# Earlier variance and first LayerNorm of the two leading pieces inside the attention phase, with the first hidden-state transpose moved one step forward

A Trainium2 kernel in raw Bass, reviewed for correctness before it was run.

## The reference

~~~python
import numpy as np
import jax
import jax.numpy as jnp
def _softmax(x, axis=-1):
    return jax.nn.softmax(x, axis=axis)
def _gelu(x):
    return jax.nn.gelu(x, approximate=True)
def _silu(x):
    return jax.nn.silu(x)
def _sigmoid(x):
    return jax.nn.sigmoid(x)
def _layernorm(x, axis=-1, eps=1e-05):
    m = jnp.mean(x, axis=axis, keepdims=True)
    v = jnp.var(x, axis=axis, keepdims=True)
    return (x - m) / jnp.sqrt(v + eps)
def _scatter_add(tgt, idx, src, axis=0):
    return tgt.at[idx].add(src)
def _segment_sum(src, seg, n):
    return jax.ops.segment_sum(src, seg, n)
kernel_name = 'mk_xattn_ffn_d1_seqx_r8_70d7e3'
def setup_inputs(seed: int=0):
    np.random.seed(seed)
    _w = jnp.asarray
    def _rec_inputs():
        import jax
        import jax.numpy as jnp
        _rk = jax.random.key(seed)
        x = -0.0003929 + 0.9999 * jax.random.normal(jax.random.fold_in(_rk, 1), (128, 64, 128), jnp.float32)
        _lenS = 64 - jax.random.randint(jax.random.fold_in(_rk, 7), (128,), 0, max(1, 64 // 4) + 1, jnp.int32)
        _lenS2 = 64 - jax.random.randint(jax.random.fold_in(_rk, 8), (128,), 0, max(1, 64 // 4) + 1, jnp.int32)
        _ctx_1024P = jax.random.normal(jax.random.fold_in(_rk, 11), (128, 16, 128), jnp.float32)
        _ctx_1024c = jax.random.dirichlet(jax.random.fold_in(_rk, 511), 0.3 * jnp.ones((16,), jnp.float32), (128, 64))
        _ctx_1024t = jnp.einsum('bsk,bkd->bsd', _ctx_1024c, _ctx_1024P)
        _ctx_1024t = _ctx_1024t * jax.lax.rsqrt(jnp.mean(jnp.square(_ctx_1024t)) + 1e-12) * 0.953939
        ctx_1024 = 2.81802e-05 + 1.00001 * (_ctx_1024t + 0.3 * jax.random.normal(jax.random.fold_in(_rk, 611), (128, 64, 128), jnp.float32))
        return (x, ctx_1024)
    x, ctx_1024 = _rec_inputs()
    def _L0_xattn_setup():
        import jax, jax.numpy as jnp
        import numpy as np
        EPS = 1e-08
        LN_EPS = 1e-05
        def _layernorm(x, g, b):
            mu = jnp.mean(x, axis=-1, keepdims=True)
            var = jnp.var(x, axis=-1, keepdims=True)
            return (x - mu) * jax.lax.rsqrt(var + LN_EPS) * g + b
        def _prob(x):
            x = jnp.tanh(x) * 0.499 + 0.5
            return jnp.clip(x / (jnp.sum(x, axis=-1, keepdims=True) + EPS), EPS)
        key = jax.random.key(seed)
        ks = jax.random.split(key, 8)
        B, N, D = (8, 256, 128)
        H = 4 * D
        s = 0.02
        return {'q': jax.random.normal(ks[0], (B, N, D), jnp.float32), 'k': jax.random.normal(ks[1], (B, N, D), jnp.float32), 'v': jax.random.normal(ks[2], (B, N, D), jnp.float32), 'W_diff': jax.random.normal(ks[3], (D, D), jnp.float32) * s, 'b_diff': jnp.zeros((D,), jnp.float32), 'ln_g': jnp.ones((D,), jnp.float32), 'ln_b': jnp.zeros((D,), jnp.float32), 'W1': jax.random.normal(ks[4], (H, D), jnp.float32) * s, 'b1': jnp.zeros((H,), jnp.float32), 'W2': jax.random.normal(ks[5], (D, H), jnp.float32) * s, 'b2': jnp.zeros((D,), jnp.float32)}
    _L0_xattn_all = _L0_xattn_setup()
    _L0_xattn_in = {k: v for k, v in _L0_xattn_all.items() if k in ('W_diff', 'b_diff', 'ln_g', 'ln_b', 'W1', 'b1', 'W2', 'b2')}
    del _L0_xattn_all
    def _L0_ffn_setup():
        import jax, jax.numpy as jnp
        import numpy as np
        FP8_MAX = 448.0
        SCALE = 1.0
        _FP8_DTYPE = getattr(jnp, 'float8_e4m3fn', jnp.float16)
        def quantize_e4m3(t, scale):
            return jnp.clip(t / scale, -FP8_MAX, FP8_MAX).astype(_FP8_DTYPE)
        key = jax.random.key(seed)
        kx, kw = jax.random.split(key)
        B, N, C, F = (8, 512, 128, 128)
        x = jax.random.normal(kx, (B, N, C), dtype=jnp.float32)
        weight = jax.random.normal(kw, (F, C), dtype=jnp.float32) * 0.02
        bias = jnp.zeros((F,), dtype=jnp.float32)
        return {'x': x, 'weight': weight, 'bias': bias}
    _L0_ffn_all = _L0_ffn_setup()
    _L0_ffn_in = {k: v for k, v in _L0_ffn_all.items() if k in ('weight', 'bias')}
    del _L0_ffn_all
    return {'x': x, 'ctx_1024': ctx_1024, 'L0_xattn_W_diff': _L0_xattn_in['W_diff'], 'L0_xattn_b_diff': _L0_xattn_in['b_diff'], 'L0_xattn_ln_g': _L0_xattn_in['ln_g'], 'L0_xattn_ln_b': _L0_xattn_in['ln_b'], 'L0_xattn_W1': _L0_xattn_in['W1'], 'L0_xattn_b1': _L0_xattn_in['b1'], 'L0_xattn_W2': _L0_xattn_in['W2'], 'L0_xattn_b2': _L0_xattn_in['b2'], 'L0_ffn_weight': _L0_ffn_in['weight'], 'L0_ffn_bias': _L0_ffn_in['bias']}
def reference(x, ctx_1024, L0_xattn_W_diff, L0_xattn_b_diff, L0_xattn_ln_g, L0_xattn_ln_b, L0_xattn_W1, L0_xattn_b1, L0_xattn_W2, L0_xattn_b2, L0_ffn_weight, L0_ffn_bias):
    import jax
    import jax.numpy as jnp
    def _L0_xattn_ref(q, k, v, W_diff, b_diff, ln_g, ln_b, W1, b1, W2, b2):
        import jax, jax.numpy as jnp
        import numpy as np
        EPS = 1e-08
        LN_EPS = 1e-05
        def _layernorm(x, g, b):
            mu = jnp.mean(x, axis=-1, keepdims=True)
            var = jnp.var(x, axis=-1, keepdims=True)
            return (x - mu) * jax.lax.rsqrt(var + LN_EPS) * g + b
        def _prob(x):
            x = jnp.tanh(x) * 0.499 + 0.5
            return jnp.clip(x / (jnp.sum(x, axis=-1, keepdims=True) + EPS), EPS)
        D = q.shape[-1]
        q_prob = _prob(q)
        k_prob = _prob(k)
        log_ratio = jnp.log(q_prob) - jnp.log(k_prob)
        sid = jnp.einsum('bnd,bmd->bnm', q_prob - k_prob, log_ratio)
        sid_sim = -sid
        attn = jax.nn.softmax(sid_sim / D ** 0.5, axis=-1)
        attn_feat = jnp.einsum('bnm,bmd->bnd', attn, v)
        f_diff = (v - attn_feat) @ W_diff.T + b_diff + q
        h = _layernorm(f_diff, ln_g, ln_b)
        mlp = jax.nn.gelu(h @ W1.T + b1, approximate=False) @ W2.T + b2
        out = mlp + f_diff
        return _layernorm(out, ln_g, ln_b)
    def _L0_ffn_ref(x, weight, bias):
        import jax, jax.numpy as jnp
        import numpy as np
        FP8_MAX = 448.0
        SCALE = 1.0
        _FP8_DTYPE = getattr(jnp, 'float8_e4m3fn', jnp.float16)
        def quantize_e4m3(t, scale):
            return jnp.clip(t / scale, -FP8_MAX, FP8_MAX).astype(_FP8_DTYPE)
        B, N, C = x.shape
        x2d = x.reshape(B * N, C)
        x_mat = quantize_e4m3(x2d, SCALE).astype(jnp.float16)
        w_mat = quantize_e4m3(weight, SCALE).astype(jnp.float16)
        out2d = (x_mat @ w_mat.T).astype(jnp.float32) * (SCALE * SCALE)
        out2d = out2d + bias
        return out2d.reshape(B, N, -1)
    x = x + _L0_xattn_ref(_layernorm(x, axis=-1), ctx_1024, ctx_1024, L0_xattn_W_diff, L0_xattn_b_diff, L0_xattn_ln_g, L0_xattn_ln_b, L0_xattn_W1, L0_xattn_b1, L0_xattn_W2, L0_xattn_b2)
    x = x + _L0_ffn_ref(_layernorm(x, axis=-1), L0_ffn_weight, L0_ffn_bias)
    return x
_drawn_inputs = setup_inputs
def setup_inputs(seed=0):
    import zlib
    import numpy as np
    out = dict(_drawn_inputs(seed))
    spreads = {'L0_xattn_b_diff': (0.0, 0.1),
     'L0_xattn_ln_g': (1.0, 0.2),
     'L0_xattn_ln_b': (0.0, 0.1),
     'L0_xattn_b1': (0.0, 0.735),
     'L0_xattn_b2': (0.0, 0.1),
     'L0_ffn_bias': (0.0, 0.1)}
    factors = {}
    for name, (base, spread) in spreads.items():
        noise = np.random.default_rng([zlib.crc32(name.encode()), seed]).standard_normal(out[name].shape)
        drawn = base * np.exp(spread * noise) if base else spread * noise
        out[name] = jnp.asarray(drawn.astype(out[name].dtype))
    for name, factor in factors.items():
        out[name] = (out[name] * factor).astype(out[name].dtype)
    return out
~~~

## The kernel before

This version passed the check below.

Parts that the change does not touch are left out, as marked.

~~~python
from contextlib import ExitStack
import concourse.bass as bass
from concourse import mybir
F32 = mybir.dt.float32
F32R = mybir.dt.float32r
BF16 = mybir.dt.bfloat16
F16 = mybir.dt.float16
F8 = mybir.dt.float8e4
ALU = mybir.AluOpType
ACT = mybir.ActivationFunctionType
AX = mybir.AxisListType
P = 128
LN_EPS = 1e-5
PROB_EPS = 1e-8
TANH_GAIN, TANH_SHIFT = 0.499, 0.5
E4M3FN_MAX = 448.0
E4M3_SAFE = 128.0
class Piece:
    def __init__(self, n, at, g):
        self.n, self.at, self.g, self.buf, self.live = n, at, g, n % 2, True
NO_PIECE = Piece(-1, 0, 0)
NO_PIECE.live = False
def pieces_of(sizes):
    return [Piece(n, sum(sizes[:n]), g) for n, g in enumerate(sizes)]
def wait(eng, sem, count):
    if count <= 0:
        return
    eng.wait_ge(sem, count)
def is_piece(k, n):
    return k.live and k.n == n
def run_steps(pieces, last_lag, step):
    for n in range(len(pieces) + last_lag):
        step(lambda lag, n=n: pieces[n - lag] if 0 <= n - lag < len(pieces) else NO_PIECE)
def xattn_ffn_kernel(nc, x, ctx_in, W_diff, b_diff, ln_g, ln_b, W1, b1, W2, b2, Wf, bf, out):
    B, S, D = x.shape
    HID = W1.shape[0]
    HB = HID // P
    assert D == P and 2 * S == P
    T = B * S // P
    G = 4
    C = G * D
    NC = T // G
    chunks = pieces_of([G] * NC)
    pairs = pieces_of([G] * (NC - 1) + [2] * 2)
    pieces = pieces_of([G] * (NC - 1) + [2] * 2)
    NA, NP = len(pairs), len(pieces)
    EPW = 256
    x_d = x.rearrange("b s d -> (b s) d").rearrange("(t p) d -> p t d", p=P)
    ctx_d = ctx_in.rearrange("b s d -> (b s) d").rearrange("(t p) d -> p t d", p=P)
    out_d = out.rearrange("b s d -> (b s) d").rearrange("(t p) d -> p t d", p=P)
    EARLY = 2
    NORMS = NC - 2
    BF_HERE = NP - 3
    XQ_HERE = NP - 4
    XQ_ACT = NP - 3
    with ExitStack() as ctx:
        def sb(name, shape, dt=F32):
            return ctx.enter_context(nc.sbuf_tensor(name, shape, dt))
        def sem(name):
            return ctx.enter_context(nc.semaphore(name))
        bank = [ctx.enter_context(nc.psum_tensor(f"bank{i}", [P, 512], F32)) for i in range(8)]
        X = sb("X", [P, T * D])
        TQK = sb("TQK", [P, 2 * T * D])
        TQ = TQK[:, 0:T * D]
        TK = TQK[:, T * D:2 * T * D]
        F = sb("F", [P, T * D])
        PV = sb("PV", [P, T * (D + 1)])
        SUM = sb("SUM", [P, 2 * T])
        SUMQ, SUMK = SUM[:, 0:T], SUM[:, T:2 * T]
        NORM = sb("NORM", [P, 2 * T])
        RNORM = sb("RNORM", [P, 2 * T])
        GAINQ = sb("GAINQ", [P, T])
        GAINK = sb("GAINK", [P, T])
        HALFK = sb("HALFK", [P, T])
        SHIFT = sb("SHIFT", [P, T])
        NRATIO = sb("NRATIO", [P, T])
        LRATIO = sb("LRATIO", [P, T])
        VARF = NRATIO
        RSTDF = HALFK
        ident = sb("ident", [P, P])
        half_c = sb("half_c", [P, 1])
        pow_c = sb("pow_c", [P, 2 * G])
        eps_c = sb("eps_c", [P, 2 * G])
        WdT = sb("WdT", [P, D])
# ... lines 85 to 132 left out
        VT_B, P_B = (bank[0], bank[7]), (bank[1], bank[2], bank[6])
        D_B, L_B, S_B, EP_B = bank[2], bank[3], (bank[4], bank[7]), (bank[5], bank[6], bank[1])
        M1_B, M2_B, HT_B, XQ_B, FF_B = (bank[2], bank[3], bank[7]), (bank[4], bank[1]), bank[0], bank[5], bank[6]
        def last_of(at):
            return [k for k in (at(5), at(4)) if k.live and (k.n >= XQ_HERE) == (k is at(4))]
        def chunk(t, k):
            return t[:, k.at * D:(k.at + k.g) * D]
        def buf(t, k, width=C):
            return t[:, k.buf * width:k.buf * width + k.g * width // G]
        def by_act(k):
            return k.g // 2
        def by_dve(k):
            return 3 if k.g == G else k.g
        def wholes(n):
            return min(n, NC - 1)
        def tile(t, k, i):
            return t[:, k.buf * C + i * D:k.buf * C + (i + 1) * D]
        def hid(k, j):
            return hid_c[:, (k.buf * HB + j) * C:(k.buf * HB + j) * C + k.g * D]
        def m1_bank(k, j):
            return M1_B[(HB * k.n + j) % 3][:, 0:k.g * D]
        def ep_bank(k, i):
            return EP_B[(k.at + i) // 2 % 3]
        def tanh_both(k):
            return TQK[:, :].rearrange("p (s c) -> p s c", s=2)[:, :, k.at * D:(k.at + k.g) * D]
        def ln_both(k):
            return LN_c[:, :].rearrange("p (b s c) -> p b s c", b=2, s=2)[:, k.buf, :, 0:k.g * D]
        def ln_tile(side, k, i):
            at = (2 * k.buf + side) * C + i * D
            return LN_c[:, at:at + D]
        def tiles(ap):
            return ap.rearrange("p (t d) -> p t d", d=D)
        def of_tiles(t, k):
            return t[:, k.at:k.at + k.g]
        def per_tile(t, k, i):
            return t[:, k.at + i:k.at + i + 1]
        def all_tile(t, k, i, width=D):
            return t[:, (k.at + i) * width:(k.at + i + 1) * width]
        def over_tiles(row, g=G):
            return row.unsqueeze(1).broadcast_to([P, g, D])
        def over_features(col, g):
            return col.unsqueeze(2).broadcast_to([P, g, D])
        def pv_chunk(k):
            w = D + 1
            return PV[:, k.at * w:(k.at + k.g) * w].rearrange("p (t w) -> p t w", w=w)[:, :, 0:D]
        wd_in, bd_in, rows_in, w_in, wf_in, consts = (
            sem("wd_in"), sem("bd_in"), sem("rows_in"), sem("w_in"), sem("wf_in"), sem("consts"))
# ... lines 180 to 198 left out
        kpart, kpart_act, ln_ready, diff_ready, lr_ready = (
            sem("kpart"), sem("kpart_act"), sem("ln_ready"), sem("diff_ready"), sem("lr_ready"))
        qpart, diff_pool, lnq_pool, lr_pool = sem("qpart"), sem("diff_pool"), sem("lnq_pool"), sem("lr_pool")
        dT_ps, dT_sb, lT_ps, lT_sb = sem("dT_ps"), sem("dT_sb"), sem("lT_ps"), sem("lT_sb")
        s_ps, e_ready, ep_ps, rden, f_half = sem("s_ps"), sem("e_ready"), sem("ep_ps"), sem("rden"), sem("f_half")
        fvar_ready, feps_ready = sem("fvar_ready"), sem("feps_ready")
        h_ready, hT_ps, hi_ready, lo_ready = sem("h_ready"), sem("hT_ps"), sem("hi_ready"), sem("lo_ready")
        m1_ps, gelu_ready, m2_ps, o_ready = sem("m1_ps"), sem("gelu_ready"), sem("m2_ps"), sem("o_ready")
        fln_ready, frstd, ovar_ready, oeps_ready, orstd_ready = (
            sem("fln_ready"), sem("frstd"), sem("ovar_ready"), sem("oeps_ready"), sem("orstd_ready"))
        xn_ready, x1_ready, x1_bn, x1_halves, x1_terms, x1_var, x1_rstd = (
            sem("xn_ready"), sem("x1_ready"), sem("x1_bn"), sem("x1_halves"), sem("x1_terms"), sem("x1_var"),
# ... lines 211 to 216 left out
        CONSTS = 8
        W_AT = 6
        block = ctx.enter_context(nc.Block())
        @block.sync
        def _(sp):
# ... lines 222 to 244 left out
            def phase3(at):
# ... lines 246 to 248 left out
                k = at(3)
                if k.live and k.n < XQ_HERE:
                    sp.wait_ge(xq16_ready, k.n + 1)
                    wait(sp, ff_ps, k.n - 1)
# ... lines 253 to 256 left out
        def _(pool):
# ... lines 258 to 282 left out
            def phase2(at):
                k = at(0)
                if k.live:
# ... lines 286 to 288 left out
                    for i in range(by_act(k), k.g):
                        last = pool.tensor_scalar(tile(diff_c, k, i), all_tile(TK, k, i), per_tile(GAINK, k, i),
                                                  per_tile(SHIFT, k, i), ALU.mult, ALU.add)
                    last.then_inc(kpart, 1)
                    if k.g == G:
                        i = G - 1
                        pool.wait_ge(kpart, k.n + 1)
                        if is_piece(k, 0):
                            pool.wait_ge(norms, 2)
                        pool.tensor_scalar(qpart_c, all_tile(TQ, k, i), per_tile(GAINQ, k, i), None,
                                           ALU.mult).then_inc(qpart, 1)
                        pool.wait_ge(qpart, k.n + 1)
                        pool.tensor_tensor(tile(diff_c, k, i), qpart_c, tile(diff_c, k, i),
                                           ALU.add).then_inc(diff_pool, 1)
                        pool.wait_ge(ln_ready, k.n + 1)
                        if is_piece(k, 0):
                            pool.wait_ge(lratio, 1)
                        pool.tensor_scalar(ln_tile(0, k, i), ln_tile(0, k, i), per_tile(LRATIO, k, i), None,
                                           ALU.add).then_inc(lnq_pool, 1)
                        pool.wait_ge(lnq_pool, k.n + 1)
# ... lines 309 to 364 left out
            def norm_power(v):
                pool.wait_ge(fvar_ready, v.n + 1)
                two = slice(pieces[v.n // 2 * 2].at, v.at + v.g)
                cols = two.stop - two.start
                pool.tensor_tensor(VARF[:, two], VARF[:, two], eps_c[:, 0:cols], ALU.add).then_inc(feps_ready, 1)
                pool.wait_ge(feps_ready, v.n // 2)
                pool.tensor_tensor(RSTDF[:, two], VARF[:, two], pow_c[:, 0:cols], ALU.pow).then_inc(frstd, 1)
            def phase3(at):
                k = at(0)
                if k.live and k.n > 0:
                    add_b2(k)
                x1 = at(3)
                if x1.live and x1.n < XQ_ACT:
                    x1_power(x1)
                o = at(2)
                if o.live:
                    out_power(o)
                if x1.live and x1.n < XQ_ACT:
                    add_bf(x1)
                v = at(-4)
                if v.live and (v.n % 2 == 1 or v.n == NP - 1):
                    norm_power(v)
            norm_power(pieces[3])
# ... lines 388 to 400 left out
        def _(act):
# ... lines 402 to 406 left out
            def phase1(at):
                k = at(0)
                if k.live:
                    act.wait_ge(ctx_sem[k.buf], 16 * (k.n // 2 + 1))
                    for i in range(k.g):
                        last = act.activation(all_tile(TK, k, i), tile(ctx_c, k, i), ACT.Tanh,
                                              accum_out=per_tile(SUMK, k, i))
                    last.then_inc(tanh_k, 1)
                    act.wait_ge(vT_ps, k.n + 1)
                    wait(act, P_ps, k.n - 1)
                    act.activation(buf(vT_c, k), VT_B[k.buf][:, 0:k.g * D], ACT.Copy).then_inc(vT_sb, 1)
                k = at(1)
                if k.live:
                    act.wait_ge(P_ps, k.n + 1)
                    if is_piece(k, 0):
                        act.wait_ge(consts, CONSTS)
                    act.activation(pv_chunk(k), tiles(P_B[k.n % 3][:, 0:k.g * D]), ACT.Copy).then_inc(P_sb, 1)
                k = at(2)
                if k.live:
                    act.wait_ge(q_ready, k.n + 1)
                    for i in range(k.g):
                        last = act.activation(all_tile(TQ, k, i), all_tile(F, k, i), ACT.Tanh,
                                              accum_out=per_tile(SUMQ, k, i))
                    last.then_inc(tanh_q, 1)
                if is_piece(k, W_AT + 2):
                    act.wait_ge(w1u_sb, 1)
                    act.wait_ge(w_in, 16 * 5)
                    act.activation(W1h[:, :], W1u, ACT.Identity, scale=g_col[:, 0:1]).then_inc(w_sb, 1)
            run_steps(chunks, 2, phase1)
            act.preload_act_table_set("natural_log_exp_and_others")
            def upper_half(h):
                act.wait_ge(hT_ps, h.n + 1)
                wait(act, m1_ps, HB * (h.n - 1))
                act.activation(buf(hTh, h), HT_B[:, 0:h.g * D], ACT.Copy).then_inc(hi_ready, 1)
            def gelu(m, j):
                act.wait_ge(m1_ps, HB * m.n + (j + 1))
                if j == 0:
                    wait(act, m2_ps, m.n - 1)
                act.activation(hid(m, j), m1_bank(m, j), ACT.Gelu, bias=b1c[:, j:j + 1]).then_inc(gelu_ready, 1)
            def squares(k):
                act.wait_ge(f_half, (k.at + k.g) // 2)
                for i in range(k.g):
                    last = act.activation(all_tile(TK, k, i), all_tile(F, k, i), ACT.Square,
                                          scale=float(D) ** -0.5, accum_out=per_tile(VARF, k, i))
                last.then_inc(fvar_ready, 1)
            def kparts(k):
                wait(act, dT_ps, k.n - 1)
                if is_piece(k, NORMS):
                    act.wait_ge(norms, 2)
                for i in range(by_act(k)):
                    last = act.activation(tile(diff_c, k, i), all_tile(TK, k, i), ACT.Identity,
                                          bias=per_tile(SHIFT, k, i), scale=per_tile(GAINK, k, i))
                last.then_inc(kpart_act, 1)
            def phase2(at):
                k = at(0)
                if k.live:
                    wait(act, lr_ready, k.n - 1)
                    wait(act, lr_pool, wholes(k.n - 1))
                    wait(act, lT_ps, k.n - 1)
                    act.activation(ln_both(k), tanh_both(k), ACT.Ln, bias=half_c[:, 0:1],
                                   scale=TANH_GAIN).then_inc(ln_ready, 1)
                if is_piece(k, 0):
                    act.wait_ge(norms, 2)
                    act.activation(LRATIO[:, :], NRATIO[:, :], ACT.Ln).then_inc(lratio, 1)
                k = at(2)
                if k.live:
                    act.wait_ge(s_ps, k.n + 1)
                    wait(act, ep_ps, k.n - 1)
                    act.activation(buf(E_c, k, G * S), S_B[k.buf][:, 0:k.g * S], ACT.Exp,
                                   scale=-float(D) ** -0.5).then_inc(e_ready, 1)
                if is_piece(k, NA - 1):
                    act.preload_act_table_set("gelu_and_others")
                    gelu(pieces[0], 0)
                    gelu(pieces[0], 1)
                    squares(pieces[2])
                    upper_half(pieces[1])
                    gelu(pieces[0], 2)
                    squares(pieces[3])
                    gelu(pieces[0], 3)
                k = at(1)
                if k.live:
                    wait(act, s_ps, k.n - 1)
                    act.wait_ge(dT_ps, k.n + 1)
                    act.activation(buf(dT_c, k), D_B[:, 0:k.g * D], ACT.Copy).then_inc(dT_sb, 1)
                    act.wait_ge(lT_ps, k.n + 1)
                    act.activation(buf(lT_c, k), L_B[:, 0:k.g * D], ACT.Copy).then_inc(lT_sb, 1)
                k = at(-1)
                if k.live:
                    kparts(k)
                k = at(0)
                if k.n >= NA - 2 and k.live:
                    first = pieces[k.n - (NA - 2)]
                    squares(first)
                    act.wait_ge(fvar_ready, first.n + 1)
                    act.activation(of_tiles(VARF, first), of_tiles(VARF, first), ACT.Ln,
                                   bias=eps_c[:, 0:1]).then_inc(fln_ready, 1)
                    act.wait_ge(fln_ready, first.n + 1)
                    act.activation(of_tiles(RSTDF, first), of_tiles(VARF, first), ACT.Exp,
                                   scale=-0.5).then_inc(frstd, 1)
                if is_piece(at(2), NA - 2):
                    upper_half(pieces[0])
            act.wait_ge(w_done, 1)
            act.wait_ge(b1_ready, 1)
            act.wait_ge(sel_ready, 1)
            act.wait_ge(norms, 1)
            kparts(pairs[0])
            run_steps(pairs, 2, phase2)
            def rounded(q):
                act.wait_ge(ff_ps, q.n + 1)
                wait(act, y_ready, q.n - 1)
                act.activation(buf(r16_c, q), FF_B[:, 0:q.g * D], ACT.Copy).then_inc(r16_ready, 1)
            def out_squares(o):
                act.wait_ge(o_ready, o.n + 1)
                wait(act, oeps_ready, o.n - 1)
                for i in range(o.g):
                    last = act.activation(all_tile(TK, o, i), all_tile(F, o, i), ACT.Square,
                                          scale=float(D) ** -0.5,
                                          accum_out=sso[:, o.buf * G + i:o.buf * G + i + 1])
                last.then_inc(ovar_ready, 1)
            def phase3(at):
                h, m, o, c = at(0), at(1), at(2), at(3)
                if m.live and m.n > 0:
                    gelu(m, 0)
                    gelu(m, 1)
                if is_piece(m, 1):
                    act.wait_ge(wf_ps, 1)
                    act.activation(WfT[:, :], XQ_B[:, 0:D], ACT.Copy).then_inc(wf_sb, 1)
                if h.live and h.n > 1:
                    upper_half(h)
                q = at(5)
                if q.live and q.n < XQ_HERE:
                    rounded(q)
                if o.live and not is_piece(m, NP - 1):
                    out_squares(o)
                if m.live and m.n > 0:
                    gelu(m, 2)
                    gelu(m, 3)
# ... lines 544 to 546 left out
                if v.live:
                    squares(v)
                if c.live and c.n < XQ_HERE:
                    act.wait_ge(xq_ready, c.n + 1)
                    if c.n > 1:
# ... lines 552 to 554 left out
            def quantise(q):
                act.wait_ge(nmr_ready, q.n - XQ_ACT + 1)
                wait(act, xqT_ps, q.n - 1 - XQ_HERE)
                for i in range(q.g):
                    at_i = q.buf * G + i
                    last = act.activation(tile(xq_c, q, i), all_tile(F, q, i), ACT.Identity,
                                          bias=nmr[:, at_i:at_i + 1], scale=xrstd[:, at_i:at_i + 1],
                                          saturate=False)
                last.then_inc(xq_act, 1)
# ... lines 564 to 581 left out
        def _(dve):
            def centre_row(row, steps_before):
# ... lines 584 to 587 left out
                dve.wait_ge(row_step, n + 2)
                return dve.tensor_scalar(row, row, row_mean[:, :], None, ALU.subtract)
            def split_row(row, hl, steps_before):
                n = steps_before
                dve.tensor_copy(hl, row).then_inc(hl_step, 1)
                dve.wait_ge(hl_step, n + 1)
                low = hl[S:P, :]
                return dve.tensor_tensor(low, row[S:P, :], low.bitcast(F32), ALU.subtract)
            dve.memset(sel_raw, 0.0).then_inc(sel_step, 1)
            dve.wait_ge(sel_step, 1)
# ... lines 598 to 619 left out
            def stats_var(k, terms, done):
                mv = xmv[:, k.buf * G * 2:(k.buf * G + k.g) * 2].rearrange("p (t s) -> p t s", s=2)
                dve.wait_ge(terms, k.n + 1)
                dve.tensor_tensor(buf(xvar, k, G), buf(xgap, k, G), mv[:, :, 1], ALU.add).then_inc(done, 1)
            def take_norms(first, end, part):
                cols, n = slice(first * G, end * G), 2 * part
                sums, norm, rnorm = (t[:, :].rearrange("p (s t) -> p s t", s=2)[:, :, cols] for t in (SUM, NORM, RNORM))
                dve.wait_ge(tanh_k, end)
# ... lines 628 to 641 left out
            def phase1(at):
                s, q, r = at(0), at(1), at(3)
                if s.live:
                    dve.wait_ge(x_in[s.buf], 16 * (s.n // 2 + 1))
                    for i in range(s.g):
                        last = dve.bn_stats(xstat[:, (s.buf * G + i) * 6:(s.buf * G + i + 1) * 6], all_tile(X, s, i))
                    last.then_inc(x_bn, 1)
                if r.live:
# ... lines 650 to 655 left out
                if is_piece(r, W_AT + 1):
                    dve.tensor_copy(W2T[:, :], bank[4][:, :]).then_inc(wt_sb, 1)
                if is_piece(q, NC - 1):
                    dve.wait_ge(w_sb, 1)
                    dve.scalar_tensor_tensor(out=W1l[:, :], in0=bank[3][:, :], scalar=g_col[:, 0:1],
# ... lines 661 to 667 left out
                if q.live:
                    dve.wait_ge(x_rstd, q.n + 1)
                    for i in range(q.g):
                        m = (q.buf * G + i) * 2
                        last = dve.tensor_scalar(all_tile(F, q, i), all_tile(X, q, i), xmv[:, m:m + 1],
                                                 xrstd[:, q.buf * G + i:q.buf * G + i + 1], ALU.subtract, ALU.mult)
                    last.then_inc(q_ready, 1)
                if is_piece(r, NORMS - 1):
                    take_norms(0, NORMS, 0)
                    dve.wait_ge(b1_ps, 1)
                    dve.tensor_tensor(b1c[:, :], bank[5][:, 0:HB], b1_raw[:, :], ALU.add).then_inc(b1_ready, 1)
            run_steps(chunks, 3, phase1)
            take_norms(NORMS, NC, 1)
            def take_h(h):
                wait(dve, hT_ps, h.n - 1)
                dve.tensor_tensor(tiles(h_c[h.buf][:, 0:h.g * D]), tiles(chunk(F, h)), over_features(of_tiles(RSTDF, h), h.g),
                                  ALU.mult).then_inc(h_ready, 1)
            def lower_half(h):
                dve.wait_ge(hi_ready, h.n + 1)
                dve.tensor_tensor(buf(hTl, h), HT_B[:, 0:h.g * D], buf(hTh, h).bitcast(F32),
                                  ALU.subtract).then_inc(lo_ready, 1)
            def phase2(at):
                k = at(0)
                if k.live:
                    dve.wait_ge(kpart_act, k.n + 1)
                    dve.wait_ge(kpart, k.n + 1)
                    for i in range(by_dve(k)):
                        last = dve.scalar_tensor_tensor(out=tile(diff_c, k, i), in0=all_tile(TQ, k, i),
                                                        scalar=per_tile(GAINQ, k, i),
                                                        in1=tile(diff_c, k, i), op0=ALU.mult, op1=ALU.add)
                    last.then_inc(diff_ready, 1)
                    dve.wait_ge(ln_ready, k.n + 1)
                    if is_piece(k, 0):
                        dve.wait_ge(lratio, 1)
                    for i in range(by_dve(k)):
                        last = dve.scalar_tensor_tensor(out=ln_tile(1, k, i), in0=ln_tile(0, k, i),
                                                        scalar=per_tile(LRATIO, k, i), in1=ln_tile(1, k, i),
                                                        op0=ALU.add, op1=ALU.subtract)
                    last.then_inc(lr_ready, 1)
                if is_piece(k, NA - 1):
                    dve.wait_ge(frstd, 1)
                    take_h(pieces[0])
                k = at(2)
                if is_piece(k, NA - 2):
                    lower_half(pieces[0])
                if k.live:
                    dve.wait_ge(ep_ps, k.n + 1)
                    for i in range(0, k.g, 2):
                        o = k.buf * G + i
                        last = dve.reciprocal(nrden[:, o:o + 2],
                                              ep_bank(k, i)[:, :].rearrange("p (t w) -> p t w", w=EPW)[:, :, D])
                    last.then_inc(rden, 1)
                    dve.wait_ge(rden, k.n + 1)
                    for i in range(k.g):
                        ep = ep_bank(k, i)[:, (i % 2) * EPW:(i % 2) * EPW + D]
                        last = dve.scalar_tensor_tensor(out=all_tile(F, k, i), in0=ep,
                                                        scalar=nrden[:, k.buf * G + i:k.buf * G + i + 1],
                                                        in1=all_tile(F, k, i), op0=ALU.mult, op1=ALU.add)
                        if i % 2 == 1:
                            last.then_inc(f_half, 1)
                if is_piece(k, NA - 2):
                    dve.wait_ge(frstd, 2)
                    dve.wait_ge(dT_ps, NA - 1)
                    take_h(pieces[1])
                if is_piece(k, NA - 1):
                    lower_half(pieces[1])
            dve.wait_ge(rows_in, 16 * 3)
            centre_row(b2_r, 2).then_inc(rows_ready, 1)
            dve.wait_ge(pq_ready, NC)
            run_steps(pairs, 2, phase2)
            def output(o):
                dve.wait_ge(m2_ps, o.n + 1)
                dve.wait_ge(b2_added[o.n % 3], 16 * (o.n // 3 + 1))
                dve.tensor_tensor(chunk(F, o), M2_B[o.buf][:, 0:o.g * D], chunk(F, o), ALU.add).then_inc(o_ready, 1)
            def residual(x1):
                dve.wait_ge(orstd_ready, x1.n + 1)
                for i in range(x1.g):
                    last = dve.scalar_tensor_tensor(out=all_tile(F, x1, i), in0=all_tile(F, x1, i),
                                                    scalar=orstd[:, x1.buf * G + i:x1.buf * G + i + 1],
                                                    in1=g_r, op0=ALU.mult, op1=ALU.mult)
                last.then_inc(xn_ready, 1)
                dve.wait_ge(xn_ready, x1.n + 1)
                dve.tensor_tensor(chunk(F, x1), chunk(X, x1), chunk(F, x1), ALU.add).then_inc(x1_ready, 1)
            def x1_moments(x1):
                dve.wait_ge(x1_ready, x1.n + 1)
                for i in range(x1.g):
                    at_i = x1.buf * G + i
                    last = dve.bn_stats(xstat[:, at_i * 6:at_i * 6 + 6], all_tile(F, x1, i))
                last.then_inc(x1_bn, 1)
            def quantise(q):
                wait(dve, xq16_ready, min(q.n - 1, XQ_HERE))
                wait(dve, xqT_ps, q.n - 1 - XQ_HERE)
                dve.wait_ge(x1_rstd, q.n + 1)
                for i in range(q.g):
                    m = (q.buf * G + i) * 2
                    last = dve.tensor_scalar(tile(xq_c, q, i), all_tile(F, q, i), xmv[:, m:m + 1],
                                             xrstd[:, q.buf * G + i:q.buf * G + i + 1],
                                             ALU.subtract, ALU.mult, saturate=False)
# ... lines 766 to 780 left out
            def phase3(at):
                h, o, x1, y = at(0), at(2), at(3), at(5)
                if h.live:
                    if h.n >= EARLY:
                        dve.wait_ge(frstd, EARLY + h.n // 2)
                    if h.n > 1:
                        take_h(h)
                if o.live:
                    output(o)
                if x1.live:
                    residual(x1)
                    x1_stats(x1)
                if h.live and h.n > 1:
                    lower_half(h)
                if y.live:
                    result(y)
                if x1.live and x1.n < XQ_ACT:
                    quantise(x1)
            dve.wait_ge(xb_ready, NC)
            run_steps(pieces, 1, phase3)
            full, early, last = pieces[NP - 3], pieces[NP - 2], pieces[NP - 1]
# ... lines 802 to 811 left out
        def _(pe):
# ... lines 813 to 850 left out
            for j in range(HB):
                last = pe.matmul(bank[5][:, j:j + 1], W1u[:, j * D:(j + 1) * D], b_col[:, :], start=True, stop=True)
            last.then_inc(b1_ps, 1)
            def turn_h(h):
                pe.wait_ge(h_ready, h.n + 1)
                wait(pe, lo_ready, h.n)
                wait(pe, hi_ready, h.n)
                for i in range(h.g):
                    last = pe.transpose(HT_B[:, i * D:(i + 1) * D], h_c[h.buf][:, i * D:(i + 1) * D], ident[:, :])
                last.then_inc(hT_ps, 1)
            def mlp1(m, j):
                if j == 0:
                    pe.wait_ge(hi_ready, m.n + 1)
                    pe.wait_ge(lo_ready, m.n + 1)
                wait(pe, gelu_ready, HB * m.n + (j - 2))
                ps = m1_bank(m, j)
                w_hi, w_lo = W1h[:, j * P:(j + 1) * P], W1l[:, j * P:(j + 1) * P]
                pe.matmul(ps, w_hi, buf(hTh, m), start=True, stop=False)
                pe.matmul(ps, w_hi, buf(hTl, m), start=False, stop=False)
                pe.matmul(ps, w_lo, buf(hTh, m), start=False, stop=True).then_inc(m1_ps, 1)
            def mlp2(m, j):
                if j == 0:
                    wait(pe, o_ready, m.n - 1)
                pe.wait_ge(gelu_ready, HB * m.n + (j + 1))
                for i in range(m.g):
                    last = pe.matmul(M2_B[m.buf][:, i * D:(i + 1) * D], hid(m, j)[:, i * D:(i + 1) * D],
                                     W2T[:, j * D:(j + 1) * D], start=(j == 0 and i == 0), stop=(j == HB - 1),
                                     skip_group_check=True)
                if j == HB - 1:
                    last.then_inc(m2_ps, 1)
            def phase2(at):
                k = at(2)
                if is_piece(k, NA - 2):
                    turn_h(pieces[0])
                if k.live:
                    pe.wait_ge(e_ready, k.n + 1)
                    for i in range(k.g):
                        o = (i % 2) * EPW
                        if i % 2 == 0:
                            wait(pe, f_half, (k.at + i) // 2 - 2)
                        for b in range(2):
                            rows_b = slice(b * S, (b + 1) * S)
                            last = pe.matmul(ep_bank(k, i)[rows_b, o:o + D + 1],
                                             buf(E_c, k, G * S)[rows_b, i * S:(i + 1) * S],
                                             all_tile(PV, k, i, D + 1)[rows_b, :], start=True, stop=True)
                    last.then_inc(ep_ps, 1)
                if is_piece(k, NA - 1):
                    mlp1(pieces[0], 2)
                    turn_h(pieces[1])
                k = at(1)
                if k.live:
                    pe.wait_ge(dT_sb, k.n + 1)
                    pe.wait_ge(lT_sb, k.n + 1)
                    wait(pe, e_ready, k.n - 1)
                    for i in range(k.g):
                        for b in range(2):
                            rows_b = slice(b * S, (b + 1) * S)
                            last = pe.matmul(S_B[k.buf][rows_b, i * S:(i + 1) * S], tile(lT_c, k, i)[:, rows_b],
                                             tile(dT_c, k, i)[:, rows_b], start=True, stop=True)
                    last.then_inc(s_ps, 1)
                if is_piece(k, NA - 1):
                    mlp1(pieces[0], 0)
                    mlp1(pieces[0], 1)
                k = at(0)
                if k.live:
                    pe.wait_ge(diff_ready, k.n + 1)
                    pe.wait_ge(diff_pool, wholes(k.n + 1))
                    wait(pe, dT_sb, k.n)
                    for i in range(k.g):
# ... lines 920 to 926 left out
                    last.then_inc(lT_ps, 1)
            pe.wait_ge(pq_ready, NC)
            pe.wait_ge(w_done, 1)
            run_steps(pairs, 2, phase2)
            def phase3(at):
                h, m, q = at(0), at(1), at(4)
                if m.live and m.n > 0:
                    mlp1(m, 0)
                    mlp1(m, 1)
                if h.live and h.n > 1:
                    turn_h(h)
                if is_piece(m, 1):
                    pe.wait_ge(f_half, T // 2)
                    pe.wait_ge(wf_q, 1)
                    pe.transpose(XQ_B[:, 0:D], wq[1], ident[:, :]).then_inc(wf_ps, 1)
                if is_piece(q, 0):
                    pe.wait_ge(wf_sb, 1)
                if m.live:
# ... lines 945 to 950 left out
                    mlp2(m, 3)
                if q.live and q.n >= XQ_HERE:
                    if q.n < XQ_ACT:
                        pe.wait_ge(xq_ready, q.n + 1)
# ... lines 955 to 960 left out
                    last.then_inc(xqT_ps, 1)
                if q.live and q.n < XQ_HERE:
                    pe.wait_ge(xqT_in[q.buf], 16 * (q.n // 2 + 1))
                if q.live and q.n >= XQ_HERE:
                    pe.wait_ge(xqT_sb, q.n - XQ_HERE + 1)
                if q.live:
# ... lines 967 to 972 left out
_INS = ['x', 'ctx_1024', 'L0_xattn_W_diff', 'L0_xattn_b_diff', 'L0_xattn_ln_g', 'L0_xattn_ln_b', 'L0_xattn_W1',
        'L0_xattn_b1', 'L0_xattn_W2', 'L0_xattn_b2', 'L0_ffn_weight', 'L0_ffn_bias']
def kernel(**inputs):
# ... lines 976 to 981 left out
    for name in _INS:
        a = _np.ascontiguousarray(inputs[name])
        arrays[f"in_{name}_dram"] = a
        args.append(nc.dram_tensor(f"in_{name}_dram", a.shape, _mybir.dt.from_np(a.dtype), kind="ExternalInput").ap())
    shape = arrays["in_x_dram"].shape
    args.append(nc.dram_tensor("out_0_dram", shape, _mybir.dt.float32, kind="ExternalOutput").ap())
    xattn_ffn_kernel(nc, *args)
    r = _run(nc, [arrays], core_ids=[0])
    return r.results[0]["out_0_dram"]
~~~

## The change

The squares that give the LayerNorm variance of the first two pieces are taken out of the crowded last steps of the attention phase. They are spread one tile per step over ScalarE's waits for the log-ratio transposes. One Ln over both pieces' columns and two Exp instructions then yield the reciprocal deviations. With these available sooner, VectorE scales piece 0, TensorE transposes it, and the high and low halves are split one step earlier than before. The feed-forward matmuls can then start without waiting at the phase boundary.

~~~diff
--- before.py
+++ after.py
@@ -48,8 +48,9 @@
     x_d = x.rearrange("b s d -> (b s) d").rearrange("(t p) d -> p t d", p=P)
     ctx_d = ctx_in.rearrange("b s d -> (b s) d").rearrange("(t p) d -> p t d", p=P)
     out_d = out.rearrange("b s d -> (b s) d").rearrange("(t p) d -> p t d", p=P)
     EARLY = 2
+    SQUARES_AT = 6
     NORMS = NC - 2
     BF_HERE = NP - 3
     XQ_HERE = NP - 4
     XQ_ACT = NP - 3
@@ -442,13 +443,15 @@
                 act.wait_ge(m1_ps, HB * m.n + (j + 1))
                 if j == 0:
                     wait(act, m2_ps, m.n - 1)
                 act.activation(hid(m, j), m1_bank(m, j), ACT.Gelu, bias=b1c[:, j:j + 1]).then_inc(gelu_ready, 1)
+            def square(k, i):
+                return act.activation(all_tile(TK, k, i), all_tile(F, k, i), ACT.Square,
+                                      scale=float(D) ** -0.5, accum_out=per_tile(VARF, k, i))
             def squares(k):
                 act.wait_ge(f_half, (k.at + k.g) // 2)
                 for i in range(k.g):
-                    last = act.activation(all_tile(TK, k, i), all_tile(F, k, i), ACT.Square,
-                                          scale=float(D) ** -0.5, accum_out=per_tile(VARF, k, i))
+                    last = square(k, i)
                 last.then_inc(fvar_ready, 1)
             def kparts(k):
                 wait(act, dT_ps, k.n - 1)
                 if is_piece(k, NORMS):
@@ -487,24 +490,29 @@
                 if k.live:
                     wait(act, s_ps, k.n - 1)
                     act.wait_ge(dT_ps, k.n + 1)
                     act.activation(buf(dT_c, k), D_B[:, 0:k.g * D], ACT.Copy).then_inc(dT_sb, 1)
+                    nth = k.n - SQUARES_AT
+                    if 0 <= nth < EARLY * G:
+                        first = pieces[nth // G]
+                        act.wait_ge(f_half, (first.at + first.g) // 2)
+                        last = square(first, nth % G)
+                        if nth % G == G - 1:
+                            last.then_inc(fvar_ready, 1)
                     act.wait_ge(lT_ps, k.n + 1)
                     act.activation(buf(lT_c, k), L_B[:, 0:k.g * D], ACT.Copy).then_inc(lT_sb, 1)
                 k = at(-1)
                 if k.live:
                     kparts(k)
-                k = at(0)
-                if k.n >= NA - 2 and k.live:
-                    first = pieces[k.n - (NA - 2)]
-                    squares(first)
-                    act.wait_ge(fvar_ready, first.n + 1)
-                    act.activation(of_tiles(VARF, first), of_tiles(VARF, first), ACT.Ln,
+                if is_piece(at(1), SQUARES_AT + EARLY * G):
+                    act.wait_ge(fvar_ready, EARLY)
+                    act.activation(VARF[:, 0:EARLY * G], VARF[:, 0:EARLY * G], ACT.Ln,
                                    bias=eps_c[:, 0:1]).then_inc(fln_ready, 1)
-                    act.wait_ge(fln_ready, first.n + 1)
-                    act.activation(of_tiles(RSTDF, first), of_tiles(VARF, first), ACT.Exp,
-                                   scale=-0.5).then_inc(frstd, 1)
-                if is_piece(at(2), NA - 2):
+                    act.wait_ge(fln_ready, 1)
+                    for first in pieces[0:EARLY]:
+                        act.activation(of_tiles(RSTDF, first), of_tiles(VARF, first), ACT.Exp,
+                                       scale=-0.5).then_inc(frstd, 1)
+                if is_piece(at(2), NA - 3):
                     upper_half(pieces[0])
             act.wait_ge(w_done, 1)
             act.wait_ge(b1_ready, 1)
             act.wait_ge(sel_ready, 1)
@@ -703,14 +711,13 @@
                         last = dve.scalar_tensor_tensor(out=ln_tile(1, k, i), in0=ln_tile(0, k, i),
                                                         scalar=per_tile(LRATIO, k, i), in1=ln_tile(1, k, i),
                                                         op0=ALU.add, op1=ALU.subtract)
                     last.then_inc(lr_ready, 1)
-                if is_piece(k, NA - 1):
+                if is_piece(k, NA - 2):
                     dve.wait_ge(frstd, 1)
+                    dve.wait_ge(diff_pool, NC - 1)
                     take_h(pieces[0])
                 k = at(2)
-                if is_piece(k, NA - 2):
-                    lower_half(pieces[0])
                 if k.live:
                     dve.wait_ge(ep_ps, k.n + 1)
                     for i in range(0, k.g, 2):
                         o = k.buf * G + i
@@ -724,8 +731,10 @@
                                                         scalar=nrden[:, k.buf * G + i:k.buf * G + i + 1],
                                                         in1=all_tile(F, k, i), op0=ALU.mult, op1=ALU.add)
                         if i % 2 == 1:
                             last.then_inc(f_half, 1)
+                if is_piece(k, NA - 3):
+                    lower_half(pieces[0])
                 if is_piece(k, NA - 2):
                     dve.wait_ge(frstd, 2)
                     dve.wait_ge(dT_ps, NA - 1)
                     take_h(pieces[1])
@@ -879,9 +888,9 @@
                 if j == HB - 1:
                     last.then_inc(m2_ps, 1)
             def phase2(at):
                 k = at(2)
-                if is_piece(k, NA - 2):
+                if is_piece(k, NA - 3):
                     turn_h(pieces[0])
                 if k.live:
                     pe.wait_ge(e_ready, k.n + 1)
                     for i in range(k.g):
~~~

## The check

The check is the build for the chip, then a run in the instruction-level simulator with its race detector on. The run must end, and the outputs must be finite and agree with the reference within bounds. The ways it can end:

A. it passes
B. a data race: two accesses to the same memory (SBUF, PSUM or DRAM) that nothing orders, a PSUM bank conflict among them
C. a semaphore race: a wait that different increments can meet, or an increment or clear that is not ordered with a wait and can change what the wait sees
D. deadlock or hang: instructions wait on each other for ever, whether the build finds the cycle, the simulator stops, or the run times out
E. NaN or inf turns up in an output or on the way
F. wrong values: finite, but they differ from the reference by more than the check allows
G. a read of memory that was never written or still holds another tile's data, or an access out of bounds
H. the build refuses the kernel: no space, an operand or instruction that the hardware rules do not allow, or a check of the builder such as low-precision accumulation
I. the chip stops the program with an error

## The review, before the run

The sizes are T=64, NC=16 and NA=NP=17. Pieces 0 to 14 hold four tiles, and pieces 15 and 16 hold two. `run_steps(pairs, 2, phase2)` runs steps 0 to 18.

**Square schedule.** `nth = k.n - SQUARES_AT` with `k = at(1)` covers k.n 6 to 13, which is steps 7 to 14. All eight tiles of pieces 0 and 1 are squared exactly once. `fvar_ready` rises at nth 3 and 7, so it holds 2 when step 15 runs `act.wait_ge(fvar_ready, EARLY)`. The Ln reads columns 0:8, all written. Later `squares` calls start at piece 2, so `norm_power`'s `v.n + 1` counts still match.

**F, read by the squares.** `act.wait_ge(f_half, (first.at + first.g) // 2)` needs 2, then 4. VectorE reaches these in its steps 2 and 3. Safe.

**TK, scratch output.** Pool and ScalarE read TK of pieces 0 and 1 in the first steps. VectorE waited on `kpart` before it produced the matching `f_half`, so Pool's reads are ordered before the overwrite. Safe.

**Aliases VARF=NRATIO and RSTDF=HALFK.** VARF is now overwritten from step 7 instead of step 15. The only visible NRATIO reader is ScalarE's own `LRATIO` Ln in step 0, after `norms` 2. RSTDF is still first written at step 15.

**fln_ready and frstd.** `fln_ready` now reaches 1 and is waited at 1. `frstd` gets two ScalarE increments. Pool's first increment follows `fvar_ready` 4, which comes after both in ScalarE's order. The waits at 1, 2 and `EARLY + h.n // 2` are unambiguous.

**Deadlock, step 15.**
- VectorE stops at `frstd` 1 after issuing `diff_ready` 16 and `lr_ready` 16.
- ScalarE's step 15 needs `s_ps` 14, `dT_ps` 15 and `lT_ps` 15, all from TensorE step 14. It needs nothing VectorE does after that stop.
- `diff_pool` 15 is Pool's piece 14, signalled in its step 14. Exactly 15 whole pieces increment it.

**Deadlock, step 16.**
- TensorE begins with `turn_h(pieces[0])`, which needs only `h_ready` 1 from VectorE step 15.
- Its next `ep` group needs `f_half` 26 and 27, which VectorE steps 14 and 15 supply.
- ScalarE ends the step with `upper_half`, which needs `hT_ps` 1.
- VectorE ends it with `lower_half`, which needs `hi_ready` 1.
- Nothing loops back. `mlp1(pieces[0], 0)` at step 17 finds both halves.

**PSUM.** HT_B is bank 0, unused by D, L, S and EP. VectorE reads it only after `hi_ready`, and `turn_h(pieces[1])` waits for both halves. MLP bank reuse is unchanged.

**Least trusted: storage behind `h_c[0]`, `hTh` and `hTl`, whose allocation is not shown.**
- `h_c[0]` is now written one step earlier. At old step 16, `ln_ready` 17 implied `lr_pool` 15. At step 15, `ln_ready` 16 implies only `lr_pool` 14. The new `dve.wait_ge(diff_pool, NC - 1)` names Pool's piece 14 and its `qpart_c`, but `kpart` 16, which VectorE waits for earlier in step 15, is raised by a later Pool instruction and already covers them.
- `h_c[1]` keeps its `dT_ps` wait.
- `hTh` buffer 0 used to be written after TensorE's whole step 16, through `hT_ps`. It is now ordered only after step 15. If it shared bytes with `LN_c` buffer 0, `diff_c` buffer 0 or the odd halves of `dT_c`/`lT_c`, the transposes of piece 16 or scores of piece 15 would race.
- Phase-1 buffers, dead TQ space or separate storage would all be safe. The explicit Pool wait suggests that overlaps were considered.

**Numerics and build.** Square, Ln, Exp and Copy were already used in this phase under the same table set, and the formula is unchanged. Slices and types are ordinary. Each `accum_out` has its own column.

Chances: A 73%, B 15%, C 2%, D 4%, E 1%, F 3%, G 1%, H 1%, I 0%.

Forecast: A

## The result

The version passed the check. It also gave the right result on a Trainium2 chip.

## An earlier try

An earlier version of this change deadlocked:

~~~text
DeadlockException: Deadlock detected!
simulate(): machine quiescent with 21 timeline(s) still parked — deadlock:
  core 0 I-1200: parked on SemWait { wait: SyncWait { sync_type: semaphore, id: 173, ant_name: Some("fvar_ready"), wait_mode: sem_ge_imm, wait_value: Some(2), wait_reg: None }, receive_overhead_ns: 8 }
  core 0 I-1202: parked on DeviceAcquire { device: Engine { engine: Activation, component: WAIT_STAGE }, role: OTHER, parts: DeviceParts { mask: 65535, mode: 0 } }
  core 0 I-1203: parked on DeviceAcquire { device: Engine { engine: Activation, component: WAIT_STAGE }, role: OTHER, parts: DeviceParts { mask: 65535, mode: 0 } }
  core 0 I-1206: parked on DeviceAcquire { device: Engine { engine: Activation, component: WAIT_STAGE }, role: OTHER, parts: DeviceParts { mask: 65535, mode: 0 } }
  core 0 I-137: parked on SemWait { wait: SyncWait { sync_type: semaphore, id: 203, ant_name: Some("xq16_ready"), wait_mode: sem_ge_imm, wait_value: Some(1), wait_reg: None }, receive_overhead_ns: 0 }
[cut]
~~~

From that version to this one:

~~~diff
--- before.py
+++ after.py
@@ -497,19 +497,19 @@
                         act.wait_ge(f_half, (first.at + first.g) // 2)
                         last = square(first, nth % G)
                         if nth % G == G - 1:
                             last.then_inc(fvar_ready, 1)
                     act.wait_ge(lT_ps, k.n + 1)
                     act.activation(buf(lT_c, k), L_B[:, 0:k.g * D], ACT.Copy).then_inc(lT_sb, 1)
                 k = at(-1)
                 if k.live:
                     kparts(k)
-                if is_piece(k, SQUARES_AT + EARLY * G):
+                if is_piece(at(1), SQUARES_AT + EARLY * G):
                     act.wait_ge(fvar_ready, EARLY)
                     act.activation(VARF[:, 0:EARLY * G], VARF[:, 0:EARLY * G], ACT.Ln,
                                    bias=eps_c[:, 0:1]).then_inc(fln_ready, 1)
                     act.wait_ge(fln_ready, 1)
                     for first in pieces[0:EARLY]:
                         act.activation(of_tiles(RSTDF, first), of_tiles(VARF, first), ACT.Exp,
                                        scale=-0.5).then_inc(frstd, 1)
                 if is_piece(at(2), NA - 3):
                     upper_half(pieces[0])
~~~

## Which parts matter

Each of these was run through the same check:

- the change without its part at lines 449 to 491 (from `last = act.activation(all_tile(TK, k, i), all_tile(F, k, i), ACT.Squar`) of the kernel before: deadlocked ("DeadlockException: Deadlock detected! / simulate(): machine quiescent with 16 timeline(s) still parked — deadlock: /   core 0 I-1214: parked on SemWait { wait: SyncWait { sync_type: semaphore, id: 173, ant_name: Some("fvar_ready"), wait_mode: sem_ge_imm, wait_value: Some(2), wait_reg: None }, receive_overhead_ns: 8 }")
- the change without its part at lines 496 to 506 (from `k = at(0)`) of the kernel before: failed with a data race ("RaceCondition: Single-core race (core 0) / READ(NRATIO) without proper synchronization with prior op WRITE(NRATIO) which is Activation instruction #267, but this READ is only synchronized with Activation instructions through #260. / Prior Instruction I-1230 : ACT Activation wait:S[f_half]>=2 out=[dt.float32@TQK_set+8192:[[16384, 128], [1, 128]], dt.float32@NRATIO_set:[[64, 128], [1, 1]]] in=[dt.float32@F_set:[[8192, 128], [1, 128]], 0, 0.08838834764831845, 0] func=ActivationFunctionType.Square ")

## Why

The sizes are NA = NP = 17 and EARLY * G = 8, and `at(lag)` in step n is piece n - lag. The places below are in order of risk.

**Where the Ln stands.**
- The spread squares run for `at(1)` = pieces 6 to 13, which is steps 7 to 14. `fvar_ready` rises at nth 3 (step 10) and nth 7 (step 14).
- `is_piece(at(1), SQUARES_AT + EARLY * G)` asks for piece 14, so `act.wait_ge(fvar_ready, EARLY)` stands in step 15, after both increments in ScalarE's order.
- The earlier try tested `is_piece(k, ...)` after `k = at(-1)`. Piece 14 is then met in step 13, when `at(1)` is piece 12, nth is 6 and the count is 1.
- In that try the wait stood in step 13 and the second increment in step 14, both in ScalarE's stream. ScalarE waited for its own later instruction. The tool shows `fvar_ready` parked at 2, with other instructions stuck behind it at the Activation wait stage.

**Who raises the count.**
- Without the spread squares, the same wait in step 15 precedes every remaining increment. The first is `squares(pieces[2])`, under `at(2)` = NA - 1, in step 18. ScalarE again blocks itself, and the run deadlocked at `fvar_ready` 2.

**What orders the squares before the Ln.**
- With the old block kept beside the new squares, step 15 squares piece 0 again and then waits for `fvar_ready` 1. Step 10 already met that count, so the wait does not order the repeated squares.
- The race report fits. The unsynchronised write is a Square with `f_half` >= 2 into the first column of NRATIO, which is VARF.
- Counting ScalarE's code forward, #260 fits step 14's `lT_c` copy. After it come one `kparts` tile, Ln, Exp, two copies and one `kparts` tile, so #267 is the repeated square. That the reader is the Ln is inferred, since the report does not name it.
- In the passing version each tile is squared once, and count 2 is the last square's own increment.

**The aliased tile.** VARF is NRATIO. The `LRATIO` Ln reads it in step 0 and raises `lratio`. VectorE waits for that before its first `lr_ready`, and ScalarE waits for `lr_ready` 1 in step 2. The first new write is in step 7.

**VectorE's earlier stop.**
- `take_h(pieces[0])` now waits for `frstd` 1 in step 15, after `diff_ready` 16 and `lr_ready` 16. ScalarE reaches the Exp in its step 15 on TensorE work up to step 14, so nothing loops.
- A larger SQUARES_AT has little room. With 8, the Exp would stand in ScalarE's step 17, behind `s_ps` 16. TensorE gives that in step 16, after `turn_h(pieces[0])`, which needs the `h_ready` that VectorE has not issued. That would be a cycle; it was not run.

**Half split.** TensorE's `turn_h`, ScalarE's `upper_half` and VectorE's `lower_half` all moved to step 16. `hT_ps` 1 and then `hi_ready` 1 order them.

**Not settled.** No run leaves out `dve.wait_ge(diff_pool, NC - 1)` or the TensorE and VectorE moves. The storage of `h_c`, `hTh` and `hTl` is in left-out lines. No timing is shown, so the gain is open too.

## On a chip

This version did run correctly on a Trainium2 chip, but one right run does not exercise every relative timing of the engines. The page "VectorE: DVE Perf Modes" reports that a ScalarE accumulator output used as the next op's `scale` is read stale when no semaphore stands between. By the code, `act.wait_ge(fvar_ready, EARLY)` and `act.wait_ge(fln_ready, 1)` put a semaphore between the squares' accumulator columns, the Ln and the Exp.

## The review in hindsight

The forecast was right. The deciding step was "`fvar_ready` rises at nth 3 and 7, so it holds 2 when step 15 runs". It turned the lag and SQUARES_AT into step numbers and placed the wait after both increments. That is exactly the relation the earlier try broke, with its wait in step 13 and the second increment in step 14.

"All eight tiles of pieces 0 and 1 are squared exactly once" also matters. The run that kept the old block squared piece 0 again, and its wait for count 1 was already met.

The doubt about storage behind `h_c[0]`, `hTh` and `hTl` rested on left-out lines. The pass shows no conflict there that the detector reported. A version without the `diff_pool` wait was not tested. The review has no real flaw on the points the runs decide.

## What to carry to other kernels

When work on one in-order engine is spread over loop steps, write down the step of each increment and the step of each wait: a test on a different lag can put the wait before its own increment, and the engine then blocks itself. When a producer is moved, remove its old copy and recheck every count, because a wait for a value that earlier trips already reached does not order what the later trip writes. When an accumulator output is read on the same engine, keep between them a wait that cannot be met before the last producer has completed, or an explicit drain.
